# A change to a kernel

A Trainium2 kernel in Tile for eight cores. Each change is traced through the code before it is run; then its result is given, and at the end why.

## The inputs

From the reference program:

~~~python
kernel_name = 'mk_macaron_d2_jaxref_r8_5e8ad3'
~~~

The reference program's inputs, by name, type and shape, before any split over the cores:

~~~text
L0_attn_x: bfloat16 [1, 2048, 256]
L0_attn_Wqd: bfloat16 [256, 64]
L0_attn_Wqu: bfloat16 [64, 256]
L0_attn_Wqr: bfloat16 [64, 1024]
L0_attn_Wkvd: bfloat16 [256, 64]
L0_attn_Wku: bfloat16 [64, 256]
L0_attn_Wvu: bfloat16 [64, 256]
L0_attn_Wkr: bfloat16 [256, 64]
L0_attn_Wo: bfloat16 [256, 256]
L0_ffn_gate_w: bfloat16 [8, 256]
L0_ffn_gate_b: bfloat16 [8]
L0_ffn_w1: bfloat16 [8, 512, 256]
L0_ffn_b1: bfloat16 [8, 512]
L0_ffn_w2: bfloat16 [8, 256, 256]
L0_ffn_b2: bfloat16 [8, 256]
L1_attn_wq_idx: bfloat16 [256, 2048]
L1_attn_wk_idx: bfloat16 [256, 128]
L1_attn_w_iw: bfloat16 [256, 16]
L1_attn_wq: bfloat16 [256, 2048]
L1_attn_wk: bfloat16 [256, 128]
L1_attn_wv: bfloat16 [256, 128]
L1_attn_wo: bfloat16 [2048, 256]
L1_ffn_W1: bfloat16 [1024, 256]
L1_ffn_W2: bfloat16 [256, 1024]
L1_ffn_W3: bfloat16 [1024, 256]
~~~

## The kernel

This version passes the check below. Parts that the changes do not touch are left out, as marked.

~~~python
import numpy as np
import ml_dtypes
import concourse.bass as bass
import concourse.tile as tile
from concourse import mybir
BF = mybir.dt.bfloat16
F32 = mybir.dt.float32
I32 = mybir.dt.int32
AF = mybir.ActivationFunctionType
OP = mybir.AluOpType
AX = mybir.AxisListType
NEG = -1e30
# ... lines 13 to 17 left out
LTINY = 1e-36
# ... lines 19 to 26 left out
def _bf(a):
    return np.ascontiguousarray(a).astype(ml_dtypes.bfloat16)
def _hadamard(n):
    h = np.ones((1, 1), np.float32)
    while h.shape[0] < n:
        h = np.block([[h, h], [h, -h]])
    return h
def _constants():
    c = {}
    p = np.arange(128)
    ident = np.eye(128, dtype=np.float32)
    sel = np.zeros((128, 128), np.float32)
    sel[np.arange(64), 64 + np.arange(64)] = 1
    sel[64 + np.arange(64), 64 + np.arange(64)] = 1
    bd = (p[:, None] // 16 == np.arange(8)[None, :]).astype(np.float32)
# ... lines 42 to 51 stand in the diff
    mk = np.zeros((8, 128, 64 + 1024), np.float32)
    for r in range(8):
        t = (8 * np.arange(256) + r).astype(np.float32)
        ang = np.outer(t, freqs)
        cos = np.tile(np.cos(ang), (1, 2)).T
        sin = np.concatenate([-np.sin(ang), np.sin(ang)], axis=1).T
        cs[r, :, :256] = np.concatenate([cos, sin], axis=0)
# ... lines 59 to 63 left out
        for kb in range(2):
# ... lines 65 to 73 left out
def kernel(tc, ins, outs):
    nc = tc.nc
    consts = _constants()
    cb_d = nc.inline_tensor(consts["cb"], name="k_cb")
    cs_d = nc.inline_tensor(consts["cs"], name="k_cs")
    mk_d = nc.inline_tensor(consts["mk"], name="k_mk")
    pid = nc.sync.partition_id()
    V, S, G, T = nc.vector, nc.scalar, nc.gpsimd, nc.tensor
    with tc.sbuf_pool(name="const", bufs=1) as cp, tc.sbuf_pool(name="work", bufs=2) as wp:
        wall = cp.tile([128, 8, 1536], BF, name="wall")
# ... lines 84 to 86 left out
        k2all = cp.tile([128, 8, 768], BF, name="k2all")
        st_ = {}
        def psum_phase(i, nb, bufs=2):
            if "cm" in st_:
                st_["cm"].__exit__(None, None, None)
            st_["cm"] = tc.psum_pool(name="psum%d" % i, bufs=1, reuse_waits="tile")
            st_["p"] = st_["cm"].__enter__()
            st_["n"] = nb
            st_["b"] = bufs
        def s3(name):
            return st_["p"].tile([128, st_["n"], 512], F32, name=name, tag="s", bufs=st_["b"])
        def acc(name, dt=F32):
            return st_["p"].tile([128, 512 if dt == F32 else 1024], dt, name=name, tag="acc", bufs=8 - st_["b"] * st_["n"])
        psum_phase(0, 2, 3)
# ... lines 101 to 107 stand in the diff
        w2n = early[:, 1024:1536].rearrange("p (a b) -> p a b", a=2)
        sid = early[:, 1536:2560].rearrange("p (a b) -> p a b", a=8)
# ... lines 110 to 116 stand in the diff
        nc.sync.dma_start(out=x0[:], in_=xv[bass.ds(pid, 1)].rearrange("o p t d -> p (o t) d"))
        smt = cp.tile([128, 512], BF, name="smt")
        b2x = cp.tile([128, 256], BF, name="b2x")
        gbB = cp.tile([128, 8], BF, name="gbB")
        V.memset(smt[:], 0.0)
        V.memset(b2x[:], 0.0)
        S.dma_start(out=smt[0:16, 0:256], in_=ins["L0_ffn_b1"].rearrange("e (c n) -> (e c) n", c=2))
# ... lines 124 to 136 stand in the diff
        mk01 = mk[:, 0:64].rearrange("p (b j) -> p b j", b=2)
        mneg = mk[:, 64:].rearrange("p (c s) -> p c s", c=2)
        def chunked(name, key, ncol, tag=None):
            t = cp.tile([128, 2, ncol], BF, name=name, tag=tag or name)
            nc.sync.dma_start(out=t[:], in_=ins[key].rearrange("(c p) n -> p c n", c=2))
            return t
        wqk = cp.tile([128, 2, 256], BF, name="wqk")
        for hf in range(2):
            nc.sync.dma_start(out=wqk[64 * hf:64 * hf + 64, 0, :], in_=ins["L0_attn_Wqu"][:, :])
# ... lines 146 to 149 left out
        for hf in range(2):
            nc.sync.dma_start(out=wqrn[64 * hf:64 * hf + 64], in_=ins["L0_attn_Wqr"].rearrange("l (h m) -> l h m", h=16))
        wqd = cp.tile([128, 2, 128], BF, name="wqd")
        for hf in range(2):
# ... lines 154 to 164 left out
        wiw = chunked("wiw", "L1_attn_w_iw", 16)
# ... lines 166 to 169 left out
        cshift = cp.tile([128, 2], F32, name="cshift")
# ... lines 171 to 174 left out
        with tc.collective(replica_groups=GROUPS, shared_outs=[wall[:], fall[:], k2all[:], oall[:]], sems=5) as cc:
            sw, sf, sk1, sk2, so = cc.sems
            wmine = cp.tile([128, 12, 128], BF, name="wmine")
            for half in range(2):
                pt = acc("ptw", BF)
                for b in range(6):
                    blk = half * 6 + b
                    if blk < 8:
                        two, c, dc = blk // 4, (blk // 2) % 2, blk % 2
# ... lines 184 to 193 left out
            cc.remote_dma_broadcast_einops(wall[:], wmine[:].rearrange("p a b -> p (a b)"), remote_sem=sw, repeat="R p f -> S p R f")
# ... lines 195 to 201 left out
            b1c = cp.tile([128, 3, 16], F32, name="b1c")
# ... lines 203 to 232 left out
            wvo = cp.tile([128, 8, 256], BF, name="wvo")
# ... lines 234 to 255 left out
            def prep_ffn_c():
# ... lines 257 to 259 left out
                cc.remote_dma_broadcast_einops(fall[:], fmine[:], remote_sem=sf, repeat="R p f -> S p R f")
            def layernorm(x, split=False):
# ... lines 262 to 286 left out
                pt = acc("ln_pt", BF)
                if split:
                    xl = wp.tile([128, 2, 256], BF, name="ln_xl", bufs=1)
                    xf = wp.tile([128, 2, 256], F32, name="ln_xf", bufs=1)
# ... lines 291 to 294 left out
                xT = wp.tile([128, 4 if split else 2, 256], BF, name="ln_xTs" if split else "ln_xT", bufs=1 if split else 2)
# ... lines 296 to 303 left out
                else:
                    V.tensor_copy(xT[:, 0, :], pt[:, 0:256])
                    S.copy(xT[:, 1, :], pt[:, 256:512])
                return xT
            def moe(x, fill=None):
                xT = layernorm(x)
                pl = acc("moe_pl")
                plv = pl[:, 0:16].rearrange("p (t e) -> p t e", t=2)
# ... lines 312 to 317 stand in the diff
                for t in range(2):
                    V.max(mx[:, t, :], lg[:, t, :])
                sm = wp.tile([128, 2, 1], F32, name="moe_sm")
                df = wp.tile([128, 2, 8], F32, name="moe_df")
                ex = wp.tile([128, 2, 8], F32, name="moe_ex")
                ms = wp.tile([128, 2, 8], F32, name="moe_ms")
                V.tensor_tensor(sm[:], mx[:, :, 0:1], mx[:, :, 1:2], OP.add)
                V.scalar_tensor_tensor(df[:], lg[:], 2.0, sm[:].to_broadcast([128, 2, 8]), OP.mult, OP.subtract)
# ... lines 326 to 380 stand in the diff
            def ffn(x):
                xT = layernorm(x)
                po = acc("ffn_po")
                pov = po[:].rearrange("p (t d) -> p t d", t=2)
                pend = []
                def down(i, y):
                    for k in range(2):
                        a = 2 * i + k
                        for t in range(2):
                            T.matmul(pov[:, t, :], y[:, k, t * 128:(t + 1) * 128], fall[:, a, 512:768],
                                     start=(a == 0 and t == 0), stop=(a == 7 and t == 1))
                for i in range(4):
                    ph = s3("ffn_ph")
                    for k in range(2):
                        a = 2 * i + k
                        for g in range(2):
# ... lines 397 to 407 stand in the diff
                        down(*pend.pop(0))
                down(*pend.pop(0))
                xo = wp.tile([128, 2, 256], F32, name="xres", bufs=2)
                V.scalar_tensor_tensor(xo[:], pov, 0.5, x[:], OP.mult, OP.add)
                return xo
            def unsafe(lsum, n):
                cl = wp.tile([128, 32], F32, name="gd_c", bufs=1)
                V.tensor_scalar(cl[:, 0:n], lsum, LMIN, LMAX, OP.max, OP.min)
                V.tensor_tensor(cl[:, 0:n], cl[:, 0:n], lsum, OP.not_equal)
                br = wp.tile([128, 1], F32, name="gd_r", bufs=1)
                V.tensor_reduce(br[:], cl[:, 0:n], AX.X, OP.max)
                bb = wp.tile([128, 1], BF, name="gd_b", bufs=1)
                V.tensor_copy(bb[:], br[:])
                pg = acc("gd_p")
# ... lines 422 to 427 stand in the diff
                late = []
                for i, b in enumerate(batches):
                    mid(b)
                    if i + 1 < len(batches):
                        front(batches[i + 1])
                    nxt = back(b)
                    for f in late:
                        f()
# ... lines 436 to 443 stand in the diff
            for w, pk in ((wkA, pkA), (wkB, pkB)):
                for i in range(4):
                    T.matmul(pk[:, 0:256], w[:, i % 2, :], xT[:, i, :], start=(i == 0), stop=(i == 3))
            k1m = cp.tile([128, 256], BF, name="k1m")
            kt = wp.tile([128, 2, 256], F32, name="a1_kt", bufs=1)
            V.tensor_tensor(kt[:, 0, :], pkA[:, 0:256], csk[:, 0, :], OP.mult)
            V.tensor_tensor(kt[:, 1, :], pkB[:, 0:256], csk[:, 1, :], OP.mult)
            V.tensor_tensor(k1m[:], kt[:, 0, :], kt[:, 1, :], OP.add)
            cc.remote_dma_broadcast_einops(k1all, k1m[:], remote_sem=sk1, repeat="R p f -> S p R f")
            psum_phase(1, 3)
            pq = acc("a1_pq")
            for i in range(4):
                T.matmul(pq[:, 0:256], wqd[:, i % 2, :], xT[:, i, :], start=(i == 0), stop=(i == 3))
            qlT = wp.tile([128, 256], BF, name="a1_qlT", bufs=1)
            V.tensor_copy(qlT[:], pq[:, 0:256])
            V.tensor_tensor(qlT[64:128, :], pq[64:128, 0:256], qlT[64:128, :], OP.subtract)
            q1 = cp.tile([128, 8, 16, 32], BF, name="q1", tag="qa")
            def qfront(hp):
                p2 = s3("a1_p2")
                for k in range(2):
# ... lines 464 to 470 stand in the diff
                for k in range(2):
                    T.matmul(p2[:, 1, k * 256:(k + 1) * 256], sel, zq[:, k, :], start=False, stop=(k == 1))
                S.copy(q1[:, :, 2 * hp:2 * hp + 2, :].rearrange("p g h t -> p h g t"), p2[:, 1, :].rearrange("p (h g t) -> p h g t", h=2, g=8))
            prev = None
            for hp in range(8):
                cur = qfront(hp)
# ... lines 477 to 480 left out
            cc.wait_inc(sk1, 16, acquire=[oall[:]])
# ... lines 482 to 494 left out
            ot = cp.tile([128, 8, 256], BF, name="ot", tag="otb")
            x2 = wp.tile([128, 2, 256], F32, name="xres", bufs=2)
            sc1 = float(1.0 / np.sqrt(80.0))
            ls1 = cp.tile([128, 8, 4], F32, name="ls1")
            def attn1(safe):
                env = {}
                def front(b):
                    g, b0, nb = b
                    ps = s3("a1_s")
                    env[b] = ps
                    qg = q1[:, g].rearrange("p h t -> p (h t)")
                    for i in range(nb):
                        T.matmul(ps[:, i, :], k1[:, b0 + i, :], qg, start=True, stop=True)
                def mid(b):
                    g, b0, nb = b
                    ps = env[b]
                    pr = wp.tile([128, 3, 512], BF, name="prob", bufs=3)
                    if safe:
                        sh = env["sh"]
                        for i in range(nb):
                            V.tensor_tensor(sh[1][:], ps[:, i, :], sh[0][:], OP.subtract)
                            maskadd(sh[1], g, b0 + i)
                            S.activation(pr[:, i, :], sh[1][:], AF.Exp, scale=sc1)
                    else:
                        S.activation(pr[:, 0:nb, :], ps[:, 0:nb, :], AF.Exp, scale=sc1, bias=cshift[:, 0:1])
                    for i in range(nb):
                        kb = b0 + i
                        if kb >= 2 * g:
                            pv4 = pr[:, i, :].rearrange("p (h t) -> p h t", h=16)
                            V.tensor_tensor(pv4, pv4, mk01[:, kb - 2 * g, :].unsqueeze(1).to_broadcast([128, 16, 32]), OP.mult)
                    env[b] = pr
                def maskadd(t, g, kb):
                    if kb >= 2 * g:
                        t3 = t[:].rearrange("p (h t) -> p h t", h=16)
                        m = mk01[:, kb - 2 * g, :].unsqueeze(1).to_broadcast([128, 16, 32])
                        V.tensor_tensor(t3, t3, m, OP.mult)
                        mm = wp.tile([128, 32], F32, name="sf_mm", bufs=1)
                        V.tensor_scalar(mm[:], mk01[:, kb - 2 * g, :], 1e30, -1e30, OP.mult, OP.add)
                        V.tensor_tensor(t3, t3, mm[:].unsqueeze(1).to_broadcast([128, 16, 32]), OP.add)
# ... lines 534 to 551 left out
                    def fin():
                        pt = acc("a1_pt", BF)
                        for k in range(2):
                            T.transpose(pt[:, k * 128:(k + 1) * 128], on[:, 2 * k:2 * k + 2, :].rearrange("p q m -> p (q m)"), ident)
                        V.tensor_copy(ot[:, :, 32 * g:32 * g + 32], pt[:, 0:256].rearrange("p (h t) -> p h t", h=8))
                        if not safe:
                            if g == 1:
                                v1half(1)
                            elif g == 2:
                                prep_ffn_a()
                            elif g == 3:
                                prep_ffn_b()
                            elif g == 4:
                                prep_ffn_c()
                    return [fin]
                if not safe:
                    bs = []
                    for g in range(8):
                        nkb = 2 * g + 2
                        bs += [(g, b0, min(3, nkb - b0)) for b0 in range(0, nkb, 3)]
                    pipeline(bs, front, mid, back)
                else:
                    mxt = wp.tile([128, 512], F32, name="sf_mx", tag="ln_xf", bufs=1)
                    tmp = wp.tile([128, 512], F32, name="sf_t", tag="a1_kt", bufs=1)
                    idf = wp.tile([128, 128], F32, name="sf_id", tag="ln_xl", bufs=1)
# ... lines 577 to 593 left out
            def rowmax(mxt, idf):
                pm = acc("sf_pm")
                for q in range(4):
                    T.transpose(pm[:, q * 128:(q + 1) * 128], mxt[:, q * 128:(q + 1) * 128], idf[:])
                m4 = wp.tile([128, 4], F32, name="sf_m4", bufs=1)
                V.tensor_reduce(m4[:], pm[:].rearrange("p (q k) -> p q k", q=4), AX.X, OP.max)
                V.tensor_copy(mxt[:].rearrange("p (q k) -> p q k", q=4), m4[:].unsqueeze(2).to_broadcast([128, 4, 128]))
                pm2 = acc("sf_pm2")
# ... lines 602 to 615 stand in the diff
            nc.sync.dma_start(out=wo[:], in_=ins["L1_attn_wo"].rearrange("(h p) d -> p h d", h=16))
            psum_phase(2, 2, 3)
# ... lines 618 to 624 stand in the diff
                pk2 = acc("a2_pk")
                for dc in range(2):
# ... lines 627 to 635 stand in the diff
                    for i in range(4):
                        h = h0 + i
# ... lines 638 to 661 stand in the diff
                (S.copy if i == 1 else V.tensor_copy)(
                    k2[:, i].rearrange("p b (r k) -> p b r k", r=8),
# ... lines 664 to 762 stand in the diff
            cc.remote_dma_broadcast_einops(oall[:], xo[:], remote_sem=so, repeat="R p f -> S p R f")
            cc.wait_inc(so, 16, acquire=[oall[:]])
            ov = outs[0][0].rearrange("(t p r) d -> p t r d", t=2, p=128, r=8)
            oa = oall[:].rearrange("p r (t d) -> p t r d", t=2)
            nc.sync.dma_start(out=ov[:, 0], in_=oa[:, 0])
            S.dma_start(out=ov[:, 1], in_=oa[:, 1])
            st_["cm"].__exit__(None, None, None)
~~~

## The check

Each version is built for the chip and then run in the instruction-level simulator with its race detector on. The run must end, and the outputs must be finite and agree with the reference within bounds. A version can fail by a data race, a semaphore race, a deadlock, NaN or inf, wrong values, a read of memory that it has not written, or a refusal by the build. The simulator fills memory that was never written with NaN and refuses most reads of bytes that still belong to an earlier tile. Tile gives a tile its slot at its first write; tiles of one tag take their slots in the order in which the code first writes them, while other ready work may be reordered; a deadlock over slots is found when the kernel is built.

## Change 1, to the kernel above

~~~diff
--- before.py
+++ after.py
@@ -42,10 +42,13 @@
     hv = np.array([4 * q + hh for hh in range(4) for q in range(2)])
     bdv = (p[:, None] // 16 == hv[None, :]).astype(np.float32)
     d32 = (p[:, None] % 32 == np.arange(32)[None, :]).astype(np.float32)
+    s4 = (p[:, None] // 32 == np.arange(4)[None, :]).astype(np.float32)
+    rep = np.zeros((128, 128), np.float32)
+    rep[p, :] = (p[:, None] % 32 == np.arange(128)[None, :] % 32)
     oh = np.zeros((128, 8, 128), np.float32)
     for e in range(8):
         oh[e, e, :] = 1
-    c["cb"] = _bf(np.concatenate([ident, _hadamard(128) / 32.0, sel, bd, bdv, d32, oh.reshape(128, 1024)], axis=1))
+    c["cb"] = _bf(np.concatenate([ident, _hadamard(128) / 32.0, sel, bd, bdv, d32, s4, rep, oh.reshape(128, 1024)], axis=1))
     freqs = 1.0 / 10000.0 ** (np.arange(0, 64, 2, dtype=np.float32) / 64)
     h8 = _hadamard(8)
     cs = np.zeros((8, 128, 768 + 8), np.float32)
@@ -101,7 +104,7 @@
         x0 = cp.tile([128, 2, 256], BF, name="x0")
         cs = cp.tile([128, 776], F32, name="cs")
         mk = cp.tile([128, 64 + 1024], BF, name="mk")
-        cb = cp.tile([128, 128 * 3 + 16 + 32], BF, name="cb")
+        cb = cp.tile([128, 128 * 4 + 16 + 32 + 4], BF, name="cb")
         oneh = cp.tile([128, 8, 128], BF, name="oneh")
         early = cp.tile([128, 3328], BF, name="early", tag="k2")
         w1n = early[:, 0:1024].rearrange("p (a b) -> p a b", a=2)
@@ -110,7 +113,7 @@
         f1n = early[:, 2560:2816]
         f3n = early[:, 2816:3072]
         vt = early[:, 3072:3328]
-        S.dma_start(out=cb[:], in_=cb_d[:, 0:432])
+        S.dma_start(out=cb[:], in_=cb_d[:, 0:564])
         S.dma_start(out=w1n, in_=ins["L0_ffn_w1"][0].rearrange("(c p two) d -> p c (two d)", c=2, p=128))
         S.dma_start(out=w2n, in_=ins["L0_ffn_w2"][0].rearrange("(c p) d -> p c d", c=2))
         xv = ins["L0_attn_x"][0].rearrange("(t p r) d -> r p t d", t=2, p=128, r=8)
@@ -124,13 +127,15 @@
         S.dma_start(out=smt[32:40, 256:512], in_=ins["L0_ffn_gate_w"][:, :])
         S.dma_start(out=b2x[0:8, :], in_=ins["L0_ffn_b2"][:, :])
         S.dma_start(out=gbB[:], in_=ins["L0_ffn_gate_b"][:].unsqueeze(0).to_broadcast([128, 8]))
-        S.dma_start(out=oneh[:], in_=cb_d[:, 432:1456].rearrange("p (e m) -> p e m", e=8))
+        S.dma_start(out=oneh[:], in_=cb_d[:, 564:1588].rearrange("p (e m) -> p e m", e=8))
         ident = cb[:, 0:128]
         had = cb[:, 128:256]
         sel = cb[:, 256:384]
         bdm = cb[:, 384:392]
         bdv = cb[:, 392:400]
         d32 = cb[:, 400:432]
+        s4 = cb[:, 432:436]
+        rep = cb[:, 436:564]
         csT = cs[:, 0:256]
         csk = cs[:, 256:768].rearrange("p (k t) -> p k t", k=2)
         sgn = cs[:, 768:776]
@@ -312,6 +317,25 @@
                 for t in range(2):
                     for dc in range(2):
                         T.matmul(plv[:, t, :], xT[:, dc, t * 128:(t + 1) * 128], gwT[:, dc, :], start=(dc == 0), stop=(dc == 1))
+                if fill:
+                    fill[0]()
+                ph_, th_, u_ = {}, {}, {}
+                def hidden(e):
+                    ph = ph_[e] = s3("moe_ph")
+                    wv_ = wall[:, e, :].rearrange("p (b m) -> p b m", m=128)
+                    for two in range(2):
+                        for c in range(2):
+                            for dc in range(2):
+                                T.matmul(ph[:, two, c * 256:(c + 1) * 256], wv_[:, two * 4 + c * 2 + dc, :], xT[:, dc, :], start=(dc == 0), stop=(dc == 1))
+                    th_[e] = [wp.tile([128, 256], BF, name="moe_th%d" % c, bufs=3) for c in range(2)]
+                    for c in range(2):
+                        k = 2 * e + c
+                        S.activation(th_[e][c][:], ph[:, 0, c * 256:(c + 1) * 256], AF.Sigmoid, bias=b1c[:, 1, k:k + 1], scale=1.702)
+                def gated(e):
+                    u_[e] = [wp.tile([128, 256], BF, name="moe_u%d" % c, bufs=2) for c in range(2)]
+                    for c in range(2):
+                        k = 2 * e + c
+                        V.scalar_tensor_tensor(u_[e][c][:], ph_[e][:, 0, c * 256:(c + 1) * 256], b1c[:, 0, k:k + 1], th_[e][c][:], OP.add, OP.mult)
                 lg = wp.tile([128, 2, 8], F32, name="moe_lg")
                 V.tensor_tensor(lg[:], plv, gbB[:].unsqueeze(1).to_broadcast([128, 2, 8]), OP.add)
                 mx = wp.tile([128, 2, 8], F32, name="moe_mx")
@@ -326,55 +350,46 @@
                 S.activation(ex[:], df[:], AF.Sigmoid)
                 V.tensor_tensor(ms[:], lg[:], mx[:, :, 1:2].to_broadcast([128, 2, 8]), OP.is_ge)
                 V.tensor_tensor(wep[:, :, 0:8], ex[:], ms[:], OP.mult)
+                if not fill:
+                    hidden(0)
+                    hidden(1)
                 pw = acc("moe_pw", BF)
                 for t in range(2):
                     T.transpose(pw[:, t * 128:(t + 1) * 128], wep[:, t, :], ident)
-                weT = wp.tile([128, 256], BF, name="moe_weT")
+                weT = wp.tile([128, 256], BF, name="moe_weT", bufs=1)
                 V.tensor_copy(weT[:], pw[:, 0:256])
                 web = wp.tile([128, 8, 256], BF, name="moe_web", bufs=1)
                 for qt in range(2):
                     pb_ = s3("moe_pb")
                     pbv = pb_[:].rearrange("p a b -> p (a b)").rearrange("p (e t) -> p e t", t=256)
                     for i in range(4):
-                        T.matmul(pbv[:, i, :], oneh2[:, qt * 4 + i, :], weT[:], start=True, stop=True)
+                        T.matmul(pbv[:, i, :], oneh[:, qt * 4 + i, :], weT[:], start=True, stop=True)
                     (V.tensor_copy if qt else S.copy)(web[:, qt * 4:qt * 4 + 4, :], pbv)
                 if fill:
-                    fill()
+                    fill[1]()
+                    hidden(0)
+                    hidden(1)
+                gated(0)
                 po = acc("moe_po")
                 pov = po[:].rearrange("p (t d) -> p t d", t=2)
                 for t in range(2):
                     T.matmul(pov[:, t, :], weT[:, t * 128:(t + 1) * 128], b2x[:], start=(t == 0), stop=False)
-                pend = []
-                def down(e, y):
+                for e in range(8):
+                    uw = [wp.tile([128, 256], BF, name="moe_uw%d" % c, bufs=2) for c in range(2)]
+                    y = [wp.tile([128, 256], BF, name="moe_y%d" % c, bufs=2) for c in range(2)]
+                    for c in range(2):
+                        G.tensor_tensor(uw[c][:], u_[e][c][:], web[:, e, :], OP.mult)
+                    if e + 2 < 8:
+                        hidden(e + 2)
+                    if e + 1 < 8:
+                        gated(e + 1)
+                    for c in range(2):
+                        k = 2 * e + c
+                        V.scalar_tensor_tensor(y[c][:], ph_[e][:, 1, c * 256:(c + 1) * 256], b1c[:, 2, k:k + 1], uw[c][:], OP.add, OP.mult)
                     for t in range(2):
                         for ic in range(2):
-                            T.matmul(pov[:, t, :], y[:, ic, t * 128:(t + 1) * 128],
+                            T.matmul(pov[:, t, :], y[ic][:, t * 128:(t + 1) * 128],
                                      wall[:, e, 1024 + ic * 256: 1024 + (ic + 1) * 256], start=False, stop=(e == 7 and ic == 1 and t == 1))
-                for e in range(8):
-                    ph = s3("moe_ph")
-                    wv_ = wall[:, e, :].rearrange("p (b m) -> p b m", m=128)
-                    for two in range(2):
-                        for c in range(2):
-                            for dc in range(2):
-                                T.matmul(ph[:, two, c * 256:(c + 1) * 256], wv_[:, two * 4 + c * 2 + dc, :], xT[:, dc, :], start=(dc == 0), stop=(dc == 1))
-                    th = wp.tile([128, 2, 256], BF, name="moe_th", bufs=3)
-                    u = wp.tile([128, 2, 256], BF, name="moe_u", bufs=3)
-                    uw = wp.tile([128, 2, 256], BF, name="moe_uw", bufs=3)
-                    y = wp.tile([128, 2, 256], BF, name="moe_y", bufs=3)
-                    for c in range(2):
-                        k = 2 * e + c
-                        S.activation(th[:, c, :], ph[:, 0, c * 256:(c + 1) * 256], AF.Sigmoid, bias=b1c[:, 1, k:k + 1], scale=1.702)
-                        V.scalar_tensor_tensor(u[:, c, :], ph[:, 0, c * 256:(c + 1) * 256], b1c[:, 0, k:k + 1], th[:, c, :], OP.add, OP.mult)
-                    G.tensor_tensor(uw[:], u[:], web[:, e, :].unsqueeze(1).to_broadcast([128, 2, 256]), OP.mult)
-                    def fin(e=e, ph=ph, uw=uw, y=y):
-                        for c in range(2):
-                            k = 2 * e + c
-                            V.scalar_tensor_tensor(y[:, c, :], ph[:, 1, c * 256:(c + 1) * 256], b1c[:, 2, k:k + 1], uw[:, c, :], OP.add, OP.mult)
-                        return lambda: down(e, y)
-                    pend.append(fin)
-                    if len(pend) > 1:
-                        pend.pop(0)()()
-                pend.pop(0)()()
                 xo = wp.tile([128, 2, 256], F32, name="xres", bufs=2)
                 V.scalar_tensor_tensor(xo[:], pov, 0.5, x[:], OP.mult, OP.add)
                 return xo
@@ -397,11 +412,11 @@
                             for dc in range(2):
                                 T.matmul(ph[:, g, k * 256:(k + 1) * 256], fall[:, a, (2 * g + dc) * 128:(2 * g + dc + 1) * 128], xT[:, dc, :],
                                          start=(dc == 0), stop=(dc == 1))
-                    th = wp.tile([128, 512], BF, name="ffn_th", tag="moe_th", bufs=3)
+                    th = wp.tile([128, 512], BF, name="ffn_th", bufs=2)
                     S.activation(th[:], ph[:, 0, :], AF.Sigmoid)
-                    u = wp.tile([128, 512], BF, name="ffn_u", tag="moe_u", bufs=3)
+                    u = wp.tile([128, 512], BF, name="ffn_u", bufs=2)
                     V.tensor_tensor(u[:], th[:], ph[:, 0, :], OP.mult)
-                    y = wp.tile([128, 2, 256], BF, name="ffn_y", tag="moe_y", bufs=3)
+                    y = wp.tile([128, 2, 256], BF, name="ffn_y", bufs=2)
                     V.tensor_tensor(y[:].rearrange("p a b -> p (a b)"), u[:], ph[:, 1, :], OP.mult)
                     pend.append((i, y))
                     if len(pend) > 1:
@@ -422,6 +437,8 @@
                 T.matmul(pg[:, 0:1], ones[:], bb[:], start=True, stop=True)
                 fl = wp.tile([1, 1], I32, name="gd_f", bufs=1)
                 V.tensor_copy(fl[:], pg[0:1, 0:1])
+                return fl
+            def load(fl):
                 return nc.values_load(fl[0:1, 0:1], min_val=0, max_val=128)
             def pipeline(batches, front, mid, back):
                 front(batches[0])
@@ -436,8 +453,7 @@
                     late = nxt or []
                 for f in late:
                     f()
-            oneh2 = oneh[:]
-            x1 = moe(x0, fill=lambda: (prep_attn1(), cc.wait_inc(sw, 16, acquire=[wall[:]])))
+            x1 = moe(x0, fill=(prep_attn1, lambda: cc.wait_inc(sw, 16, acquire=[wall[:]])))
             xT = layernorm(x1, split=True)
             pkA = acc("a1_pkA")
             pkB = acc("a1_pkB")
@@ -464,7 +480,7 @@
                     T.matmul(p2[:, 0, k * 256:(k + 1) * 256], wqZ[:, 2 * hp + k, :], qlT[:], start=True, stop=True)
                 for k in range(2):
                     T.matmul(p2[:, 1, k * 256:(k + 1) * 256], wqA[:, 2 * hp + k, :], qlT[:], start=(k == 0), stop=False)
-                zq = wp.tile([128, 2, 256], BF, name="a1_zq", bufs=3)
+                zq = wp.tile([128, 2, 256], BF, name="a1_zq", tag="ffn_th", bufs=2)
                 V.tensor_tensor(zq[:], p2[:, 0, :].rearrange("p (k t) -> p k t", k=2), csT.unsqueeze(1).to_broadcast([128, 2, 256]), OP.mult)
                 return hp, p2, zq
             def qback(hp, p2, zq):
@@ -602,14 +618,18 @@
                 for q in range(4):
                     T.transpose(pm2[:, q * 128:(q + 1) * 128], mxt[:, q * 128:(q + 1) * 128], idf[:])
                 V.tensor_copy(mxt[:], pm2[:])
+            def proj1():
+                for t in range(2):
+                    py = acc("a1_py")
+                    for h in range(8):
+                        T.matmul(py[:, 0:256], ot[:, h, t * 128:(t + 1) * 128], wvo[:, h, :], start=(h == 0), stop=(h == 7))
+                    V.tensor_tensor(x2[:, t, :], py[:, 0:256], x1[:, t, :], OP.add)
             attn1(False)
-            with tc.If(unsafe(ls1[:].rearrange("p g q -> p (g q)"), 32) > 0):
+            fl1 = unsafe(ls1[:].rearrange("p g q -> p (g q)"), 32)
+            proj1()
+            with tc.If(load(fl1) > 0):
                 attn1(True)
-            for t in range(2):
-                py = acc("a1_py")
-                for h in range(8):
-                    T.matmul(py[:, 0:256], ot[:, h, t * 128:(t + 1) * 128], wvo[:, h, :], start=(h == 0), stop=(h == 7))
-                V.tensor_tensor(x2[:, t, :], py[:, 0:256], x1[:, t, :], OP.add)
+                proj1()
             wqi = chunked("wqi", "L1_attn_wq_idx", 2048)
             wq = chunked("wq", "L1_attn_wq", 2048, tag="otb")
             wo = cp.tile([128, 16, 256], BF, name="wo", tag="wvo")
@@ -618,7 +638,7 @@
             x3 = moe(x2)
             cc.wait_inc(sf, 16, acquire=[fall[:]])
             x4 = ffn(x3)
-            psum_phase(3, 2)
+            psum_phase(3, 2, 3)
             xT = layernorm(x4)
             k2m = cp.tile([128, 3, 256], BF, name="k2m", tag="wmine")
             for i, w in enumerate((wki, wk, wv)):
@@ -627,9 +647,25 @@
                     T.matmul(pk2[:, 0:256], w[:, dc, :], xT[:, dc, :], start=(dc == 0), stop=(dc == 1))
                 (S.copy if i % 2 else V.tensor_copy)(k2m[:, i, :], pk2[:, 0:256])
             cc.remote_dma_broadcast_einops(k2all[:], k2m[:].rearrange("p a b -> p (a b)"), remote_sem=sk2, repeat="R p f -> S p R f")
+            pi = acc("a2_pi")
+            for dc in range(2):
+                for t in range(2):
+                    T.matmul(pi[:, t * 16:t * 16 + 16], xT[:, dc, t * 128:(t + 1) * 128], wiw[:, dc, :], start=(dc == 0 and t == 0), stop=(dc == 1 and t == 1))
+            iwt = cp.tile([128, 2, 16], BF, name="iwt")
+            V.tensor_copy(iwt[:].rearrange("p t h -> p (t h)"), pi[:, 0:32])
+            iwx = cp.tile([128, 2, 16, 4], BF, name="iwx")
+            V.tensor_tensor(iwx[:], iwt[:].unsqueeze(3).to_broadcast([128, 2, 16, 4]), s4.unsqueeze(1).unsqueeze(1).to_broadcast([128, 2, 16, 4]), OP.mult)
+            pj2 = acc("a2_pj2")
+            for hh in range(4):
+                T.matmul(pj2[:, hh * 32:hh * 32 + 32], rep, iwx[:].rearrange("p t (q hh) k -> p hh t q k", hh=4)[:, hh], start=True, stop=True)
+            iwc = cp.tile([128, 2, 4, 4], F32, name="iwc")
+            for hh in range(4):
+                V.tensor_copy(iwc[32 * hh:32 * hh + 32], pj2[32 * hh:32 * hh + 32, hh * 32:hh * 32 + 32].rearrange("p (t q k) -> p t k q", t=2, q=4))
+            wi = cp.tile([128, 32, 32], BF, name="wi")
+            V.tensor_tensor(wi[:], d32.unsqueeze(1).to_broadcast([128, 32, 32]),
+                            iwc[:].rearrange("p t k q -> p (t k q)").unsqueeze(2).to_broadcast([128, 32, 32]), OP.mult)
             qi = cp.tile([128, 8, 16, 32], BF, name="qi", tag="qb")
             q2 = cp.tile([128, 8, 16, 32], BF, name="q2", tag="qa")
-            n = 0
             for dst, w in ((qi, wqi), (q2, wq)):
                 for h0 in range(0, 16, 4):
                     pj = s3("a2_pj")
@@ -638,24 +674,9 @@
                         for dc in range(2):
                             T.matmul(pj[:, i // 2, (i % 2) * 256:(i % 2) * 256 + 256], w[:, dc, h * 128:(h + 1) * 128], xT[:, dc, :],
                                      start=(dc == 0), stop=(dc == 1))
-                    for k in range(2):
-                        o = dst[:, :, h0 + 2 * k:h0 + 2 * k + 2, :].rearrange("p g h t -> p h g t")
-                        iv = pj[:, k, :].rearrange("p (h g t) -> p h g t", h=2, g=8)
-                        (S.copy if k % 2 else V.tensor_copy)(o, iv)
-            pi = acc("a2_pi")
-            piv = pi[:, 0:128].rearrange("p (g h) -> p g h", g=8)
-            for g in range(8):
-                for hh in range(4):
-                    for dc in range(2):
-                        T.matmul(piv[32 * hh:32 * hh + 32, g, :], xT[:, dc, 32 * g:32 * g + 32], wiw[:, dc, :],
-                                 start=(dc == 0), stop=(dc == 1))
-            iwc = cp.tile([128, 8, 4], F32, name="iwc")
-            pih = pi[:, 0:128].rearrange("p (g q hh) -> p g q hh", g=8, q=4)
-            for hh in range(4):
-                V.tensor_copy(iwc[32 * hh:32 * hh + 32], pih[32 * hh:32 * hh + 32, :, :, hh])
-            wi = cp.tile([128, 32, 32], BF, name="wi")
-            V.tensor_tensor(wi[:], d32.unsqueeze(1).to_broadcast([128, 32, 32]),
-                            iwc[:].rearrange("p g q -> p (g q)").unsqueeze(2).to_broadcast([128, 32, 32]), OP.mult)
+                    o = dst[:, :, h0:h0 + 4, :].rearrange("p g h t -> p h g t")
+                    iv = pj[:].rearrange("p k (h g t) -> p (k h) g t", h=2, g=8)
+                    (S.copy if (h0 // 4) % 2 else V.tensor_copy)(o, iv)
             cc.wait_inc(sk2, 16, acquire=[k2all[:]])
             k2 = cp.tile([128, 3, 16, 128], BF, name="k2", tag="k2")
             for i in range(3):
@@ -664,99 +685,221 @@
                     k2all[:, :, i * 256:(i + 1) * 256].rearrange("p r (b k) -> p b r k", b=16))
             v2 = cp.tile([128, 16, 130], BF, name="v2", tag="v2")
             G.memset(v2[:, :, 128:129], 1.0)
-            for hf in range(2):
+            def v2half(hf):
                 pv_ = acc("a2_pv", BF)
                 for b in range(8):
                     T.transpose(pv_[:, b * 128:(b + 1) * 128], k2[:, 2, hf * 8 + b, :], ident)
                 S.copy(v2[:, hf * 8:hf * 8 + 8, 0:128], pv_[:].rearrange("p (b m) -> p b m", b=8))
             wallf = wall[:].rearrange("p a b -> p (a b)").bitcast(F32)
             mT = cp.tile([128, 2, 16, 128], BF, name="mT", tag="mT")
-            n = 0
-            for t in range(2):
+            cand = cp.tile([128, 2, 128], F32, name="cand")
+            dq = []
+            def drain(n):
+                for _ in range(min(n, len(dq))):
+                    dq.pop(0)()
+            def top32(src, width, wkb, dst):
+                def step(r, cur):
+                    V.max(dst[:, 8 * r:8 * r + 8], cur)
+                    if r < 3:
+                        V.match_replace(out=wkb[:, 0:width], in_to_replace=dst[:, 8 * r:8 * r + 8], in_values=cur, imm_value=NEG)
+                for r in range(4):
+                    dq.append(lambda r=r: step(r, src if r == 0 else wkb[:, 0:width]))
+            def index_units(t):
+                res = []
+                for c in range(2 * t + 2):
+                    gs = [g for g in range(4 * t, 4 * t + 4) if g >= 2 * c]
+                    per = max(1, 8 // len(gs))
+                    for q0 in range(0, 4, per):
+                        us = [(q, g) for q in range(q0, q0 + per) for g in gs]
+                        res.append((t, c, tuple(us), q0 + per == 4))
+                return res
+            env = {}
+            cnt = [0]
+            rcnt = []
+            rlb = cp.tile([128, 4096], BF, name="rlb", tag="otb")
+            rbuf = [rlb, k2all[:].rearrange("p a b -> p (a b)")]
+            def ifront(b):
+                t, c, us, last = b
+                tiles = []
+                off = 1024
+                rl_ = rbuf[len(rcnt) % 2]
+                rcnt.append(0)
+                roff = 0
+                pos = []
+                for q, g in us:
+                    N = 256 if g == 2 * c else 512
+                    if off + N > 1024 or (off % 512) + N > 512:
+                        off = 1024 if off > 512 else 512
+                    if off + N > 1024:
+                        tiles.append([s3("a2_is"), roff, 0])
+                        off = 0
+                    tl = tiles[-1]
+                    T.matmul(tl[0][:].rearrange("p a b -> p (a b)")[:, off:off + N], qi[:, g, 4 * q:4 * q + 4, :].rearrange("p h t -> p (h t)"),
+                             k2[:, 0, 4 * c:4 * c + N // 128, :].rearrange("p b s -> p (b s)"), start=True, stop=True)
+                    pos.append((q, g, tl[1] + off, N))
+                    off += N
+                    tl[2] = off
+                    roff = tl[1] + off
+                env[b] = (tiles, rl_, pos)
+            def imid(b):
+                tiles, rl_, pos = env[b]
+                for ps, ro, tot in tiles:
+                    src = ps[:].rearrange("p a b -> p (a b)")[:, 0:tot]
+                    cnt[0] += 1
+                    if cnt[0] % (2 if b[0] == 0 else 4) == 0:
+                        V.tensor_scalar(rl_[:, ro:ro + tot], src, 0.0, None, OP.max)
+                    else:
+                        S.activation(rl_[:, ro:ro + tot], src, AF.Relu)
+                drain(3)
+            def iback(b):
+                t, c, us, last = b
+                tiles, rl_, pos = env.pop(b)
+                diag = c >= 2 * t
+                if us[0][0] == 0:
+                    env["ia"] = acc("a2_ia")
+                    if diag:
+                        T.matmul(env["ia"][:], ident, mneg[:, c - 2 * t, :], start=True, stop=False)
+                ia = env["ia"]
+                for q, g, off, N in pos:
+                    T.matmul(ia[32 * (g % 4):32 * (g % 4) + 32, 0:N], wi[:, 4 * g + q, :], rl_[:, off:off + N],
+                             start=(not diag and q == 0), stop=(q == 3))
+                if last:
+                    it = wallf[:, 1024 * t + 512 * c:1024 * t + 512 * c + 512]
+                    S.copy(it, ia[:])
+                    top32(it, 512, wallf[:, 3072 + 512 * (c % 2):3584 + 512 * (c % 2)], cand[:, t, 32 * c:32 * c + 32][:] if t else cand[:, 0, 32 * c:32 * c + 32])
+                    if c == 2 * t + 1:
+                        finish(t)
+                return None
+            def finish(t):
+                n = 64 * (t + 1)
                 W = 1024 * (t + 1)
-                it = wallf[:, 1024 * t:1024 * t + W]
-                for c in range(2 * t + 2):
-                    ia = acc("a2_ia")
-                    diag = c >= 2 * t
-                    if diag:
-                        for k in range(4):
-                            T.matmul(ia[32 * k:32 * k + 32, :], ident[:, 32 * k:32 * k + 32], mneg[:, c - 2 * t, :], start=True, stop=(4 * t + k < 2 * c))
-                    gs = [g for g in range(4 * t, 4 * t + 4) if g > 2 * c]
-                    hs = [g for g in range(4 * t, 4 * t + 4) if g == 2 * c]
-                    full = [(q, g) for q in range(4) for g in gs]
-                    batches = [[(q, g, i * 512, 512) for i, (q, g) in enumerate(full[u:u + 2])] for u in range(0, len(full), 2)]
-                    if hs:
-                        batches.insert(0, [(q, hs[0], q * 256, 256) for q in range(4)])
-                    for bt in batches:
-                        ps = s3("a2_is")
-                        pf_ = ps[:].rearrange("p a b -> p (a b)")
-                        tot = sum(b[3] for b in bt)
-                        for q, g, off, N in bt:
-                            T.matmul(pf_[:, off:off + N], qi[:, g, 4 * q:4 * q + 4, :].rearrange("p h t -> p (h t)"),
-                                     k2[:, 0, 4 * c:4 * c + N // 128, :].rearrange("p b s -> p (b s)"), start=True, stop=True)
-                        rl_ = wp.tile([128, 1024], BF, name="relu", tag="prob", bufs=3)
-                        if n % 2:
-                            S.activation(rl_[:, 0:tot], pf_[:, 0:tot], AF.Relu)
-                        else:
-                            V.tensor_scalar(rl_[:, 0:tot], pf_[:, 0:tot], 0.0, None, OP.max)
-                        n += 1
-                        for q, g, off, N in bt:
-                            T.matmul(ia[32 * (g % 4):32 * (g % 4) + 32, 0:N], wi[:, 4 * g + q, :], rl_[:, off:off + N],
-                                     start=(not diag and q == 0), stop=(q == 3))
-                    S.copy(it[:, 512 * c:512 * c + 512], ia[:])
-                wk_ = wallf[:, 3072:5120]
-                m8 = wp.tile([128, 8], F32, name="m8", bufs=2)
-                cur = it
-                for rnd in range(4):
-                    V.max(m8[:], cur[:, 0:W])
-                    if rnd < 3:
-                        V.match_replace(out=wk_[:, 0:W], in_to_replace=m8[:], in_values=cur[:, 0:W], imm_value=NEG)
-                        cur = wk_
-                tau = wp.tile([128, 1], F32, name="tau")
-                V.tensor_scalar(tau[:], m8[:, 7:8], -1e29, None, OP.max)
-                mt = wp.tile([128, 2048], BF, name="mt", bufs=1)
-                V.tensor_scalar(mt[:, 0:W], it[:, 0:W], tau[:], None, OP.is_ge)
-                for hf in range(t + 1):
+                fin8 = cp.tile([128, 32], F32, name="fin8_%d" % t)
+                tau = cp.tile([128, 1], F32, name="tau%d" % t)
+                mt = wall[:, 5:7, :].rearrange("p a b -> p (a b)")[:, 0:2048] if False else mtb[:, 0:W]
+                top32(cand[:, t, 0:n], n, wallf[:, 4096:4096 + n], fin8)
+                def mk():
+                    V.tensor_scalar(tau[:], fin8[:, 31:32], -1e29, None, OP.max)
+                    V.tensor_scalar(mt, wallf[:, 1024 * t:1024 * t + W], tau[:], None, OP.is_ge)
+                def tr(hf):
                     pm = acc("a2_pm", BF)
                     for b in range(8):
                         T.transpose(pm[:, b * 128:(b + 1) * 128], mt[:, (hf * 8 + b) * 128:(hf * 8 + b + 1) * 128], ident)
                     V.tensor_copy(mT[:, t, hf * 8:hf * 8 + 8, :].rearrange("p b m -> p (b m)"), pm[:])
-            o2 = cp.tile([128, 16, 256], BF, name="o2", tag="qb")
+                dq.append(mk)
+                for hf in range(t + 1):
+                    dq.append(lambda hf=hf: tr(hf))
+            mtb = wall[:].rearrange("p a b -> p (a b)")[:, 10240:12288]
+            units = index_units(0) + index_units(1)
+            v2half(0)
+            v2half(1)
+            pipeline(units, ifront, imid, iback)
+            psum_phase(4, 2)
+            o2 = cp.tile([128, 16, 256], BF, name="o2", tag="wqi")
             x5 = wp.tile([128, 2, 256], F32, name="xres", bufs=2)
             sc2 = float(1.0 / np.sqrt(128.0))
-            for g in range(8):
-                t = g // 4
-                nkb = 2 * g + 2
-                poa = acc("a2_poa")
-                pob = acc("a2_pob")
-                pos = [poa[:, 0:258].rearrange("p (q m) -> p q m", q=2), pob[:, 0:258].rearrange("p (q m) -> p q m", q=2)]
-                qg = q2[:, g].rearrange("p h t -> p (h t)")
-                for b0 in range(0, nkb, 2):
+            ls2 = cp.tile([128, 8, 4], F32, name="ls2")
+            def attn2(safe):
+                env = {}
+                def mcol(g, kb, n):
+                    return mT[:, g // 4, kb:kb + n, 32 * (g % 4):32 * (g % 4) + 32]
+                def front(b):
+                    g, b0, nb = b
                     ps = s3("a2_s")
-                    for i in range(2):
+                    env[b] = ps
+                    qg = q2[:, g].rearrange("p h t -> p (h t)")
+                    for i in range(nb):
                         T.matmul(ps[:, i, :], k2[:, 1, b0 + i, :], qg, start=True, stop=True)
+                def maskadd(t, g, kb):
+                    t3 = t[:].rearrange("p (h t) -> p h t", h=16)
+                    m = mcol(g, kb, 1)[:, 0, :]
+                    V.tensor_tensor(t3, t3, m.unsqueeze(1).to_broadcast([128, 16, 32]), OP.mult)
+                    mm = wp.tile([128, 32], F32, name="sf_mm", bufs=1)
+                    V.tensor_scalar(mm[:], m, 1e30, -1e30, OP.mult, OP.add)
+                    V.tensor_tensor(t3, t3, mm[:].unsqueeze(1).to_broadcast([128, 16, 32]), OP.add)
+                def mid(b):
+                    g, b0, nb = b
+                    ps = env[b]
                     pr = wp.tile([128, 2, 512], BF, name="prob2", tag="prob", bufs=3)
-                    S.activation(pr[:], ps[:], AF.Exp, scale=sc2)
-                    pv4 = pr[:].rearrange("p b (h t) -> p b h t", h=16)
-                    V.tensor_tensor(pv4, pv4, mT[:, t, b0:b0 + 2, 32 * (g % 4):32 * (g % 4) + 32].unsqueeze(2).to_broadcast([128, 2, 16, 32]), OP.mult)
-                    for i in range(2):
+                    if safe:
+                        sh = env["sh"]
+                        for i in range(nb):
+                            V.tensor_tensor(sh[1][:], ps[:, i, :], sh[0][:], OP.subtract)
+                            maskadd(sh[1], g, b0 + i)
+                            S.activation(pr[:, i, :], sh[1][:], AF.Exp, scale=sc2)
+                    else:
+                        S.activation(pr[:, 0:nb, :], ps[:, 0:nb, :], AF.Exp, scale=sc2, bias=cshift[:, 1:2])
+                    pv4 = pr[:, 0:nb].rearrange("p b (h t) -> p b h t", h=16)
+                    env["n"] = env.get("n", 0) + 1
+                    (G if env["n"] % 4 == 0 else V).tensor_tensor(pv4, pv4, mcol(g, b0, nb).unsqueeze(2).to_broadcast([128, nb, 16, 32]), OP.mult)
+                    env[b] = pr
+                    drain(2)
+                def back(b):
+                    g, b0, nb = b
+                    nkb = 2 * g + 2
+                    pr = env.pop(b)
+                    if b0 == 0:
+                        poa = acc("a2_poa")
+                        pob = acc("a2_pob")
+                        env["po"] = [poa[:, 0:258].rearrange("p (q m) -> p q m", q=2), pob[:, 0:258].rearrange("p (q m) -> p q m", q=2)]
+                    pos = env["po"]
+                    for i in range(nb):
                         kb = b0 + i
                         for q in range(4):
                             T.matmul(pos[q // 2][:, q % 2, :], pr[:, i, q * 128:(q + 1) * 128], v2[:, kb, 0:129], start=(kb == 0 and q % 2 == 0), stop=(kb == nkb - 1 and q % 2 == 1))
-                on = wp.tile([128, 4, 128], BF, name="a2_on")
-                rl = wp.tile([128, 4, 1], F32, name="a2_rl")
-                for k in range(2):
-                    V.reciprocal(rl[:, 2 * k:2 * k + 2], pos[k][:, :, 128:129])
-                    V.tensor_tensor(on[:, 2 * k:2 * k + 2, :], pos[k][:, :, 0:128], rl[:, 2 * k:2 * k + 2].to_broadcast([128, 2, 128]), OP.mult)
-                pt = acc("a2_pt", BF)
-                for q in range(4):
-                    T.transpose(pt[:, q * 128:(q + 1) * 128], on[:, q, :], ident)
-                V.tensor_copy(o2[:, :, 32 * g:32 * g + 32], pt[:, 0:512].rearrange("p (h t) -> p h t", h=16))
-                if g % 4 == 3:
+                    if b0 + nb < nkb:
+                        return None
+                    on = wp.tile([128, 4, 128], BF, name="a2_on", tag="ffn_u", bufs=2)
+                    rl = wp.tile([128, 4, 1], F32, name="a2_rl")
+                    for k in range(2):
+                        V.tensor_scalar(ls2[:, g, 2 * k:2 * k + 2].unsqueeze(2), pos[k][:, :, 128:129], LTINY, None, OP.max)
+                    V.reciprocal(rl[:], ls2[:, g, :].unsqueeze(2))
+                    for k in range(2):
+                        V.tensor_tensor(on[:, 2 * k:2 * k + 2, :], pos[k][:, :, 0:128], rl[:, 2 * k:2 * k + 2].to_broadcast([128, 2, 128]), OP.mult)
+                    def fin():
+                        pt = acc("a2_pt", BF)
+                        for q in range(4):
+                            T.transpose(pt[:, q * 128:(q + 1) * 128], on[:, q, :], ident)
+                        V.tensor_copy(o2[:, :, 32 * g:32 * g + 32], pt[:, 0:512].rearrange("p (h t) -> p h t", h=16))
+                    return [fin]
+                if not safe:
+                    for gs in (range(0, 4), range(4, 8)):
+                        if gs[0] == 4:
+                            drain(99)
+                        pipeline([(g, b0, 2) for g in gs for b0 in range(0, 2 * g + 2, 2)], front, mid, back)
+                else:
+                    mxt = wp.tile([128, 512], F32, name="sf_mx", tag="ln_xf", bufs=1)
+                    tmp = wp.tile([128, 512], F32, name="sf_t", tag="a1_kt", bufs=1)
+                    idf = wp.tile([128, 128], F32, name="sf_id", tag="ln_xl", bufs=1)
+                    V.tensor_copy(idf[:], ident)
+                    for g in range(8):
+                        V.memset(mxt[:], -3e38)
+                        for kb in range(2 * g + 2):
+                            b = (g, kb, 1)
+                            front(b)
+                            V.tensor_copy(tmp[:], env.pop(b)[:, 0, :])
+                            maskadd(tmp, g, kb)
+                            V.tensor_tensor(mxt[:], mxt[:], tmp[:], OP.max)
+                        rowmax(mxt, idf)
+                        env["sh"] = (mxt, tmp)
+                        for kb in range(2 * g + 2):
+                            b = (g, kb, 1)
+                            front(b)
+                            mid(b)
+                            for f in back(b) or []:
+                                f()
+            def proj2():
+                for t in range(2):
                     py = acc("a2_py")
                     for h in range(16):
                         T.matmul(py[:, 0:256], o2[:, h, t * 128:(t + 1) * 128], wo[:, h, :], start=(h == 0), stop=(h == 15))
                     V.tensor_tensor(x5[:, t, :], py[:, 0:256], x4[:, t, :], OP.add)
+            drain(14)
+            attn2(False)
+            fl2 = unsafe(ls2[:].rearrange("p g q -> p (g q)"), 32)
+            proj2()
+            with tc.If(load(fl2) > 0):
+                attn2(True)
+                proj2()
             x6 = ffn(x5)
             xo = cp.tile([128, 512], BF, name="xo", tag="won")
             V.tensor_copy(xo[:], x6[:].rearrange("p a b -> p (a b)"))
~~~

### Trace

1. The diff in order.
- Constants: `s4` (4 columns) and `rep` (128) join `cb`; its tile grows to 564 columns, and `oneh` loads from 564:1588.
- `moe`: `fill` becomes a pair; `hidden` works two experts ahead and `gated` one, over tag `s`; `th`, `u`, `uw`, `y` are split per half.
- `ffn`: own tags with `bufs=2`; `a1_zq` joins tag `ffn_th`.
- `unsafe` returns `fl`, `load` reads it; `proj1` runs before the `If` and again inside it.
- `psum_phase(3, 2, 3)`: six banks for `s`, two for `acc`.
- Index weights `wi` now come from `iwt`, `iwx`, `pj2`, `iwc`.
- The projection copies of `qi`/`q2` are merged, one per `pj`.
- The index score becomes a pipeline: `ifront`, `imid`, `iback`, packing into `s` tiles, with relu buffers `rlb` (tag `otb`) and `k2all`; top-32 per chunk in `cand`.
- `attn2` gains a safe version, under `psum_phase(4, 2)`; `o2` moves to tag `wqi`.

2. Constants. The columns are 384 + 8 + 8 + 32 + 4 + 128 = 564, and the slices 432:436 and 436:564 match. `oneh` ends at 564 + 1024 = 1588. Closed by `cb_d[:, 0:564]`.

3. `moe` slots, tag `s`, three slots of two banks. Without `fill`, `hidden(0)` and `hidden(1)` hold two slots. The first `moe_pb` takes the third and the second waits for the copy to `web`, which needs neither expert. In the loop `hidden(2)` takes the third slot. At e=1 `hidden(3)` needs slot 0, released by the `y` of e=0, which precedes it. At e=6 and e=7 nothing is added. `th` (three) and `u` (two) suffice, since `u` of e+1 is written while only `u` of e is alive. No cycle.

4. Does `fill[0]()` between the `plv` matmuls and the `lg` add stall the two `acc` slots? `pl` is released by `V.tensor_tensor(lg[:], plv, ...)`, which depends only on `pl` and `gbB`. That add is ready whatever `prep_attn1` does, so a later `acc` tile can have its slot. The lines of `prep_attn1` are left out. With a fill, `hidden(0)` stands after `fill[1]()`, the wait on `sw`, so `wall` is waited for in code order.

5. `proj1` reads `ot` before the `If`, and the branch recomputes `ot` and `x2`. `values_load` still reads `fl`, written by `V.tensor_copy(fl[:], pg[0:1, 0:1])`. Closed.

6. Index weights. `pi` starts once, at dc=0, t=0. The t=1 columns then have clear bits, so their first matmul overwrites, as the Trainium skill's PSUM page describes. `iwx` keeps token p in column k = p//32, and `rep` spreads p%32 onto all four quadrants. `pj2` therefore holds head 4q+hh of token 32k + m%32 in (t, q, k) order. The copy reorders it to (t, k, q), whose flat index is 4(4t+k)+q = 4g+q, what `wi[:, 4 * g + q, :]` reads. Operands are PSUM to VectorE, and partition starts are multiples of 32.

7. Reused memory. `wq` (tag `otb`, 8192 bytes a partition) is last read by the `q2` projection, and `rlb` is 4096 bf16, the same bytes. `k2all` has 6144 elements and is read into `k2` before it serves as a relu buffer. In `wallf`, scores take 0:3072, scratch 3072:4096 and 4096:4224, and `mtb` 5120:6144 in F32 units. No overlap.

8. `index_units(0)`, c=0: `gs` = 0,1,2,3, `per` = 2, so the first unit is (0,0),(0,1),(0,2),(0,3),(1,0),(1,1),(1,2),(1,3). Run `ifront` with `off = 1024`.
- (q=0, g=0): g == 2c, so N=256. 1280 > 1024, a new `a2_is` tile, off=0. The matmul writes 0:256; off=256, `tl[2]`=256.
- (0,1): N=512. `(off % 512) + N` = 768 > 512, so `off = 1024 if off > 512 else 512` gives 512. 512+512 is not above 1024, so the same tile is used. The matmul writes 512:1024, `tl[2]`=1024.
- (0,2): new tile, 0:512. (0,3): 512:1024.
- (1,0): new tile, 0:256. (1,1): 512:1024. (1,2) and (1,3): a fourth tile, full.
Relu space is 4 × 1024 = 4096, which fits `rlb`.

9. Who writes columns 256:512 of the first tile? Its only writers are the two matmuls `tl[0][:]...[:, off:off + N]` of step 8, at 0:256 and 512:1024. Nothing fills the gap; no memset of an `a2_is` tile exists.

10. Who reads it? `imid` takes `src = ps[:].rearrange("p a b -> p (a b)")[:, 0:tot]` with `tot` = `tl[2]` = 1024, then `S.activation(rl_[:, ro:ro + tot], src, AF.Relu)` (cnt is 1, odd, so ScalarE). The read covers 0:1024, including 256:512.
The slots of tag `s` in phase 3 were used by eight `a2_pj` tiles, each written in full, so these PSUM bytes hold an earlier tile's data and this tile never wrote them. `iback` multiplies only `rl_[:, off:off + N]`, so the gap never reaches a score; but the read itself is refused by the check.
The removed code avoided this: the half-width heads went four to a tile, 4 × 256 = 1024, and full ones two to a tile, so `tot` was always contiguous.

11. Could a later unit hide it? t=0, c=1: g=2 gives 256 and g=3 gives 512, the same gap. For t=1, c=0 and c=1, no g equals 2c and the tiles are full. For c=2 and c=3 the gap returns. It is on every schedule.

12. Four tiles in one `ifront` against three slots: the fourth waits for the relu of the first, which depends only on its own matmuls and on a relu buffer last read two units before. That is ready work, so no certain cycle shows.

13. `ia` for c=1: quadrants 0 and 1 get only the `mneg` matmul with `stop=False`, then `S.copy(it, ia[:])`. The Trainium skill says `last_mm` has no effect on the chip and a synchronised partial read is allowed. `start=True` on 128 partitions sets all bits, so the quadrant matmuls add. With N=256 the remaining columns keep the mask. Sound values.

14. `attn2`: `ls2` is written per g before `unsafe` reads it, and `drain(14)` before `attn2(False)` completes `mT[:, 1]`. `mT[:, 0]` must be drained before g=0: `drain(14)` follows earlier `drain(3)` calls. The t=0 work queued ahead of the t=1 lists is popped first during the t=1 units, so it is done by then. `G` works on SBUF tiles only.

15. Weighing. Slot orders and index arithmetic close. Step 10 does not: a ScalarE read of columns 256:512 of a PSUM tile whose matmuls wrote only 0:256 and 512:1024, in the first index unit, independent of schedule. The build has no evident ground to refuse before it. The forecast is a refused read of bytes that this tile never wrote and that an earlier one left.

Verdict before the run: it reads memory that it has not written, or goes out of bounds (chance of passing: 9 in 100).

### Result

The version read memory that it had not written, or went out of bounds.

~~~text
concourse.bass_interp.WorkerFailure: Worker process crashed during simulation: 1 (exit code 1), 2 (exit code 1), 3 (exit code 1), 4 (exit code 1), 5 (exit code 1), 6 (exit code 1), 7 (exit code 1), 8 (exit code 1)
Worker 1 raised RuntimeError: Attempt to read data for psum tensor a2_is_3274 (id: 302) accessed memory that's potentially conflicting with
- a2_pj_3214 (line 100, id: 297)
(The other workers' errors are in this exception's `raised`, and on stderr.)
~~~

## Why change 1 failed

Another version passed the same check. Against the failing version:

~~~diff
--- before.py
+++ after.py
@@ -710,7 +710,7 @@
                     gs = [g for g in range(4 * t, 4 * t + 4) if g >= 2 * c]
                     per = max(1, 8 // len(gs))
                     for q0 in range(0, 4, per):
-                        us = [(q, g) for q in range(q0, q0 + per) for g in gs]
+                        us = sorted([(q, g) for q in range(q0, q0 + per) for g in gs], key=lambda u: u[1] == 2 * c)
                         res.append((t, c, tuple(us), q0 + per == 4))
                 return res
             env = {}
@@ -755,10 +755,14 @@
                 t, c, us, last = b
                 tiles, rl_, pos = env.pop(b)
                 diag = c >= 2 * t
-                if us[0][0] == 0:
+                if min(us)[0] == 0:
                     env["ia"] = acc("a2_ia")
                     if diag:
-                        T.matmul(env["ia"][:], ident, mneg[:, c - 2 * t, :], start=True, stop=False)
+                        if c == 2 * t:
+                            T.matmul(env["ia"][:], ident, mneg[:, 0, :], start=True, stop=False)
+                        else:
+                            for k in range(2):
+                                T.matmul(env["ia"][64 * k:64 * k + 64, :], ident[:, 64 * k:64 * k + 64], mneg[:, 1, :], start=True, stop=(k == 0))
                 ia = env["ia"]
                 for q, g, off, N in pos:
                     T.matmul(ia[32 * (g % 4):32 * (g % 4) + 32, 0:N], wi[:, 4 * g + q, :], rl_[:, off:off + N],
~~~

In `index_units(0)` with c=0 the first unit runs (0,0),(0,1),(0,2),(0,3),(1,0)… For (0,0), `N = 256 if g == 2 * c else 512` gives 256, so the first `a2_is` tile is written at 0:256. For (0,1), 256 + 512 passes the bank, so `off = 1024 if off > 512 else 512` skips to 512 and the tile is written at 512:1024; `tl[2]` becomes 1024. `imid` then reads `[:, 0:tot]`, all 1024 columns. Columns 256:512 were never written by that tile and still belong to an `a2_pj` tile that held the slot. The message names exactly this pair, `a2_is_3274` against `a2_pj_3214`; the rule, which refuses most reads of bytes that still belong to an earlier tile, is the check's.

The sorting hunk cures it: full-width heads come first and the 256-wide ones last, so pieces pack without a gap. For this unit that is six of 512, then two of 256: three full tiles and a fourth written and read at 0:512 only. The other hunks do not touch the gap: `min(us)[0]` gives the value that `us[0][0]` gave, in either order, and the `mneg` hunk, for c = 2t + 1, ends the group on partitions 0:64, where no later matmul adds.

On a chip the gap's relu lands in `rl_` columns that `iback` never multiplies, since it takes only `off:off + N`; stale finite values there reach no result. Only the checker objects.

The trace in hindsight. The forecast was right, and by the real cause: steps 8 to 10 give the packing, the missing writer and the wide read, and the message confirms the pair, including the `a2_pj` owner named in step 10.

Step 11 holds: the gap returns for t=0, c=1 and for t=1, c=2 and c=3.

Step 11's "t=1, c=0 and c=1, no g equals 2c" is true, since g is 4 to 7.

Step 7 holds: `mtb` is 10240:12288 in bf16, which is 5120:6144 in F32, clear of the scores and the scratch.



Step 4 rested on left-out lines. Step 12 is borne out as far as slots go: the failing version was built, and a deadlock over slots is found at the build. Steps 13 and 14 were not reached by its run; the pass does not test step 13's open group on quadrants 0 and 1, since the passing version ends it with `stop=(k == 0)`.

To carry over. When pieces of different width are packed into banked PSUM tiles and then read as one span, run the packing by hand for the first mixed unit and check that every column up to the recorded end has a writer.
